# A change to a kernel

A Trainium2 kernel in raw Bass. Each change is traced through the code before it is run; then its result is given, and at the end why.

## The inputs

The reference program's inputs, by name, type and shape:

~~~text
x: float32 [2048, 128]
adj: int32 [2048, 2048]
L0_gnn_W: float32 [128, 128]
L0_gnn_b_W: float32 [128]
L0_gnn_a_vec: float32 [256]
L0_gnn_b_a: float32 [1]
L0_ffn_Wr: float32 [128, 64]
L0_ffn_br: float32 [64]
L0_ffn_W1: float32 [64, 128, 256]
L0_ffn_b1: float32 [64, 256]
L0_ffn_W2: float32 [64, 256, 128]
L0_ffn_b2: float32 [64, 128]
~~~

## The kernel

This version passes the check below. Parts that the changes do not touch are left out, as marked.

~~~python
from contextlib import ExitStack
import concourse.bass as bass
from concourse import mybir
def build(nc, x, adj, weights, biases, w1, b1, w2, b2, out):
    F32, BF16, I32, U32 = mybir.dt.float32, mybir.dt.bfloat16, mybir.dt.int32, mybir.dt.uint32
    ALU, ACT = mybir.AluOpType, mybir.ActivationFunctionType
    AX = mybir.AxisListType
    P = 128
    N, D = x.shape
    T = N // P
    E = b2.shape[0]
    HID = w2.shape[2] * P
    HB = HID // P
    TOPK = 2
    GRP = 4
    START = [0, 4, 8, 10, 12, 14, T]
    NG = len(START) - 1
    SIZE = [START[q + 1] - START[q] for q in range(NG)]
    SLOT = [0, GRP, 0, 2, GRP, GRP + 2]
    COUNTED = 2
    LAST = [START[q + 1] - 1 for q in range(NG)]
    PLACED = [(0, 0, 8), (0, 1, 9), (0, 2, 10), (0, 3, 11), (1, 4, 12), (1, 5, 13), (1, 6, 13), (1, 7, 14), (2, 8, 15), (2, 9, 15)]
    LNS = [(t, t + 2) for t in range(0, T - 2, 2)] + [(T - 2, T - 1), (T - 1, T)]
    CB = 4
    ROW = D + 2
    ID_COL, GATE_COL = D, D + 1
    NB = TOPK * N // P + 1
    NG2 = (NB + 1) // 2
    STRIDE = N + 2
    DUMP = TOPK * N
    PAIRS = NB + E - 1
    UH, UY, UG = 4, 2, 8
    UW, RING, LATE = 4, 48, 4
    PACK = 4
    WORDS = -(-PAIRS // PACK)
    TAB = PACK * WORDS
    assert TOPK * E == P and TAB <= P and NB <= 64 and E <= 64
    EPS = 1e-5
    SLOPE = 0.2
    PENALTY = 2.0 ** 53
    HIGHEST = 3.0e38
    MAGIC = 1.5 * 2.0 ** 23
    ROUND = (P - 1) / (2.0 * P)
    AHEAD = 3
    ctx = ExitStack()
    with ctx:
        def sb(name, shape, dt=F32):
            return ctx.enter_context(nc.sbuf_tensor(name, shape, dt))
        def sem(name):
            return ctx.enter_context(nc.semaphore(name))
        table = nc.dram_tensor("table", (E * STRIDE + TOPK * P, ROW), I32, kind="Internal").ap()
        result = nc.dram_tensor("result", (DUMP + E + TOPK * P, D), F32, kind="Internal").ap()
        HEAD = 8
        arena = sb("arena", [P, HEAD * HID + 12 * N + 2 * T])
        def carver(at):
            def carve(width, *dims):
                view = arena[:, at[0]:at[0] + width]
                at[0] += width
                return view
            return carve
# ... lines 61 to 65 left out
        z_r = carve(3 * N).rearrange("p (s n) -> p s n", s=3)
        pt_r = carve(2 * T * P).rearrange("p (s t i) -> p s t i", s=2, t=T)
# ... lines 68 to 75 left out
        hT = carve(UH * HB * P).rearrange("p (u b i) -> p u b i", u=UH, b=HB)
        b1p = carve(HB * TAB).rearrange("p (b i) -> p b i", b=HB)
        words = carve(2 * WORDS).bitcast(I32).rearrange("p (k i) -> p k i", k=2)[0:1, :, :]
        above, mask = (carve(TAB) for _ in range(2))
        w_later, w_here = (carve(NG2)[0:E, :] for _ in range(2))
        w_done = carve(NB)[0:E, :]
        in_block = carve(P)[0:E, :]
        gidx = carve(NG2).bitcast(I32)
        slot_id = carve(2 * NG2).bitcast(I32)
        slot_gate = carve(2 * NG2)
        rtab = carve(NB).bitcast(I32)[0:1, :]
        comb = carve(T * TOPK * E).rearrange("p (t k e) -> p t k e", t=T, k=TOPK)
        zl = xT_all[:, 0:TOPK * T * D].rearrange("p (k t d) -> p k t d", k=TOPK, t=T)
        xh, xhT = z_r[:, 1, :].rearrange("p (t d) -> p t d", t=T), z_r[:, 2, :]
        s8 = sb("s8", [P, T])
        xs = sb("xs", [P, T, D])
        w2s = sb("w2s", [P, RING, HB, D])
        rows_in = sb("rows_in", [P, NG2, 2, ROW])
        rows_out = rows_in[:, 0:T, :, :]
        x2T = sb("x2T", [P, GRP * P])
        a2rep, bwrep, a2w = (x2T[:, k * P:(k + 1) * P] for k in range(3))
        ident = sb("ident", [P, P])
        before = sb("before", [P, P], BF16)
        upto = sb("upto", [P, P], BF16)
        ones = sb("ones", [P, P], BF16)
        iota_p = sb("iota_p", [P, P])
        iota_i = sb("iota_i", [P, P], I32)
        iota_e, iota_b = iota_p[:, 0:E], iota_p[:, 0:NB]
        ones_f = sb("ones_f", [E, P])
        before_f, upto_f, upto_h = (sb(f"{k}_f", [E + 1, E]) for k in ("before", "upto", "upto_half"))
# ... lines 106 to 113 left out
        padrow = sb("padrow", [P, 1 + TOPK, ROW])
        first_row = sb("first_row", [E, 1])
        pad_at = sb("pad_at", [E, 1], I32)
        sidx = sb("sidx", [P, 1])
# ... lines 118 to 123 left out
        r_lo, r_hi, r_blk = (sb(f"r_{k}", [E + 1, TAB]) for k in ("lo", "hi", "blk"))
# ... lines 125 to 127 left out
        pidx = sb("pidx", [P, 1])
# ... lines 129 to 131 left out
        w_s, wt_s, wr_s = wts[:, 0:D], wts[:, D:2 * D + 1], wts[:, 2 * D + 1:2 * D + 1 + E]
# ... lines 133 to 135 left out
        hbias, br_s = bss[:, 0:D + 1], bss[:, D + 1:D + 1 + E]
# ... lines 137 to 162 left out
        bank = [ctx.enter_context(nc.psum_tensor(f"bank{i}", [P, 512], F32)) for i in range(8)]
        OB, M0, M1 = bank[4:6], bank[6], bank[7]
        LB, RB = [M0] * (NG - 1) + [bank[1]], [M1] * (NG - 1) + [bank[2]]
# ... lines 166 to 179 left out
        s_set = sem("s_set")
        s_rows = sem("s_rows")
# ... lines 182 to 185 left out
        s_pool = sem("s_pool")
# ... lines 187 to 192 left out
        s_xTs = sem("s_xTs")
        s_wa = sem("s_wa")
        s_was = sem("s_was")
        s_tr = sem("s_tr")
        s_trs = sem("s_trs")
        s_h = sem("s_h")
        s_hs = sem("s_hs")
        s_pen = sem("s_pen")
        s_z = sem("s_z")
        s_s8 = sem("s_s8")
# ... lines 203 to 225 left out
        s_cnt = sem("s_cnt")
# ... lines 227 to 266 left out
        def hp(p, b):
            return bank[2 * (p % 2) + b][:, 0:P]
        def yp(p):
            return bank[4 + p % UY][:, 0:D]
        def xp(b):
            return bank[6 + b % 2][:, 0:2 * P]
        def kept(q):
            return slice(SLOT[q], SLOT[q] + SIZE[q])
        def low(t):
            return low_r[:, t % 2, :]
        def load_words(engine, name, k, i0, i1):
            regs = [engine.alloc_register(f"{name}{i}") for i in range(i0, i1)]
            engine.load(regs, words[0:1, k, i0:i1])
            return [engine.snap(r, min_val=0, max_val=64 ** PACK - 1) for r in regs]
        def field(regs, p, most):
            return nc.s_assert_within(regs[p // PACK] // 64 ** (p % PACK) % 64, 0, most,
                                      skip_runtime_bounds_check_because="the table's numbers are in range by construction")
        def block_of(regs, p):
            return field(regs, p, NB - 1)
        def slot_of(regs, p):
            return field(regs, p, RING - 1)
# ... lines 288 to 325 left out
        def _(pool):
            def link(ins, n=[0]):
                n[0] += 1
                ins.then_inc(s_pl, 1)
                pool.wait_ge(s_pl, n[0])
            def load(t):
                if t >= 4:
                    pool.wait_ge(s_pen, t - 3)
                pool.dma_start(adj_r[:, t % 4, :], adj[t * P:(t + 1) * P, :]).then_inc(d_adj[t % 4], 16)
            pool.memset(expo[:, :], -0.5)
            link(pool.memset(ident[:, :], 0.0))
            pool.affine_select(out=ident[:, :], in_=ident[:, :], compare_op=ALU.not_equal, fill=1.0,
                               base=0, pattern=[[-1, P]], channel_multiplier=1).then_inc(s_const, 1)
            pool.memset(h[:, :, D + 1:D + 2], 1.0).then_inc(s_pool, 1)
            link(pool.memset(ones[:, :], 1.0))
            pool.affine_select(out=before[:, :], in_=ones[:, :], compare_op=ALU.is_gt, fill=0.0,
                               base=0, pattern=[[1, P]], channel_multiplier=-1).then_inc(s_pool, 1)
            pool.affine_select(out=upto[:, :], in_=ones[:, :], compare_op=ALU.is_ge, fill=0.0,
                               base=0, pattern=[[1, P]], channel_multiplier=-1).then_inc(s_pool, 1)
            pool.iota(iota_i[:, :], pattern=[[1, P]], base=0, channel_multiplier=0)
            pool.iota(ids[:, :, :], pattern=[[1, T], [N, TOPK]], base=0, channel_multiplier=T)
# ... lines 347 to 349 left out
            pool.tensor_copy(rows_out[:, :, :, ID_COL], ids[:, :, :])
            pool.memset(cnt[:, 0, :], 0.0).then_inc(s_pool, 1)
            load(0)
            for c in range(4):
# ... lines 354 to 362 left out
            def rstd_of(i):
                t0, t1 = LNS[i]
                pool.wait_ge(s_ve2, i + 1)
                pool.tensor_tensor(rstd2[:, t0:t1], ve2[:, t0:t1], expo[:, t0:t1], ALU.pow).then_inc(s_rstd2, 1)
                pool.wait_ge(s_rstd2, i + 1)
                pool.tensor_tensor(nm2[:, t0:t1], nm2[:, t0:t1], rstd2[:, t0:t1], ALU.mult).then_inc(s_nm2, 1)
            def counts(q):
                pool.wait_ge(s_both, q + 1)
                b = both[:, kept(q), :]
                acc = cnt[:, q, :]
                for g in range(SIZE[q] - 1):
                    link(pool.tensor_tensor(cnt_t[:, g % 2, :], acc, b[:, g, :], ALU.add))
                    acc = cnt_t[:, g % 2, :]
                pool.tensor_tensor(cnt[:, q + 1, :], acc, b[:, SIZE[q] - 1, :], ALU.add).then_inc(s_cnt, 1)
            def place(q, t):
                pool.wait_ge(s_pos, q + 1)
                for k in range(TOPK):
                    pool.indirect_dma_start(table[:, :], bass.IndirectOffsetOnAxis(pos[:, t, k:k + 1], 0),
                                            rows_out[:, t, k, :].bitcast(I32), None).then_inc(d_put, 16)
            load(4)
            pool.tensor_copy(before_f[0:E, :], before[0:E, 0:E])
# ... lines 384 to 395 left out
            for s in range(T):
                if s + 5 < T:
                    load(s + 5)
                if s >= 4 and s % 2 == 0:
                    rstd_of(s // 2 - 2)
                for q in range(COUNTED):
                    if s == LAST[q] + 4:
                        counts(q)
                for q, t, at in PLACED:
                    if s == at:
                        place(q, t)
            rstd_of(6)
            rstd_of(7)
            for t in (10, 11):
                place(3, t)
            rstd_of(8)
            for q in range(4, NG):
                for t in range(START[q], START[q + 1]):
                    place(q, t)
            pool.wait_ge(s_rows, 1)
            pool.wait_ge(s_pad, 1)
            pool.indirect_dma_start(table[:, :], bass.IndirectOffsetOnAxis(pad_at[:, 0:1], 0),
                                    padrow[0:E, 0, :].bitcast(I32), None).then_inc(d_put, 16)
            pool.wait_ge(s_gidx, 1)
            pool.wait_ge(d_tail, 16)
# ... lines 421 to 430 left out
            for b in range(NB):
# ... lines 432 to 435 left out
                else:
                    pairs_through = pool.value_load(rtab[:, b:b + 1], min_val=1, max_val=PAIRS)
                    pool.wait_ge(e_acc, pairs_through)
                    pool.nop(nofuse=True)
                    pool.tensor_scalar(y_all[:, b, :], y_all[:, b, :], slot_gate[:, b:b + 1], None, ALU.mult).then_inc(e_gated, 1)
                    pool.wait_ge(e_gated, b + 1)
                pool.indirect_dma_start(result[:, :], bass.IndirectOffsetOnAxis(slot_id[:, b:b + 1], 0),
                                        y_all[:, b, :], None).then_inc(e_put, 16)
        @block.scalar
        def _(act):
            act.dma_start(wts[:, :], weights).then_inc(d_wts, 16)
            act.dma_start(bss[:, :], biases.to_broadcast([P, D + 1 + E])).then_inc(d_bss, 16)
            act.wait_ge(d_wts, 16)
            act.activation(a2rep[:, :], a_s[:, 1:2].to_broadcast([P, P]), ACT.Copy)
            act.activation(bwrep[:, :], bw_c[:, 0:1].to_broadcast([P, P]), ACT.Copy)
            act.activation(a_sum[:, :], a_s[:, 0:1], ACT.Identity, bias=a_s[:, 1:2]).then_inc(s_prep, 1)
            def scale(c):
                act.wait_ge(s_nm, c + 1)
                for t in range(4 * c, 4 * c + 4):
                    ins = act.activation(xh[:, t, :], xs[:, t, :], ACT.Identity, bias=nm2[:, t:t + 1], scale=rstd[:, t:t + 1])
                ins.then_inc(s_norm, 1)
            def trow_evac(b):
                act.wait_ge(s_tr, b + 1)
                act.activation(trow[:, 512 * b:512 * b + 512], bank[b][:, :], ACT.Copy, scale=-1.0).then_inc(s_trs, 1)
            scale(0)
            act.wait_ge(s_wa, 1)
            act.wait_ge(d_bss, 16)
            act.activation(a2w[:, :], bank[4][:, 0:P], ACT.Copy)
            act.activation(wt_s[:, D:D + 1], bank[5][:, 0:1], ACT.Copy)
            act.activation(hbias[:, D:D + 1], bank[6][:, 0:1], ACT.Identity, bias=hbias[:, D:D + 1]).then_inc(s_was, 1)
            scale(1)
            scale(2)
            trow_evac(0)
            trow_evac(1)
            act.wait_ge(s_xT, 4)
            act.activation(xhT[:, 1536:2048], bank[3][:, :], ACT.Copy).then_inc(s_xT3, 1)
            trow_evac(2)
            trow_evac(3)
            def scores(t):
                if t in (0, 4):
                    act.wait_ge(s_s8, 1 + t // 4)
                act.wait_ge(s_z, t + 1)
                act.activation(r8[:, t:t + 1], tneg[:, t:t + 1], ACT.Relu, bias=s8[:, t:t + 1], scale=SLOPE - 1.0).then_inc(s_rv, 1)
                act.wait_ge(s_rv, t + 1)
                act.activation(c_lo[:, t:t + 1], tneg[:, t:t + 1], ACT.Identity, bias=r8[:, t:t + 1], scale=-SLOPE).then_inc(s_lo, 1)
                act.wait_ge(s_lo, t + 1)
                act.activation(low(t), z_r[:, t % 3, :], ACT.Identity, bias=c_lo[:, t:t + 1], scale=SLOPE).then_inc(s_low, 1)
            def evac(t):
                for b in range(4):
                    for q in range(NG):
                        if b == 2 and t == LAST[q] + 2:
                            route_a(q)
                    act.wait_ge(s_pt, 4 * t + b + 1)
                    if t >= 2:
                        act.wait_ge(s_o, t - 1)
                    act.activation(pt_r[:, t % 2, CB * b:CB * b + CB, :].rearrange("p c i -> p (c i)"),
                                   bank[b][:, :], ACT.Exp, scale=-1.0).then_inc(s_ea, 1)
            def norm(t):
                act.wait_ge(s_nm2, t // 2 + 1 if t < T - 1 else T // 2 + 1)
                act.activation(rows_out[:, t, :, 0:D],
                               xs[:, t, :].rearrange("p (k d) -> p k d", k=1).to_broadcast([P, TOPK, D]),
                               ACT.Identity, bias=nm2[:, t:t + 1], scale=rstd2[:, t:t + 1]).then_inc(s_row, 1)
            def route_a(q):
                act.wait_ge(s_x2t, q + 1)
                n = SIZE[q] * P
                act.activation(x2T[:, 0:n], LB[q][:, 0:n], ACT.Copy).then_inc(s_x2s, 1)
            def route_b(q):
                n = SIZE[q]
                act.wait_ge(s_gd, q + 1)
                act.activation(ge[:, 0:n], gd[:, 0:n], ACT.Exp).then_inc(s_ge, 1)
            for s in range(T):
                scores(s)
                if s == 1:
                    act.wait_ge(s_rows, 1)
                    act.dma_start(table[E * STRIDE:E * STRIDE + TOPK * P, :].rearrange("(p j) w -> p (j w)", j=TOPK),
                                  padrow[:, 1:1 + TOPK, :].rearrange("p j w -> p (j w)").bitcast(I32)).then_inc(d_tail, 16)
                if s >= 4 and s % 2 == 0:
                    norm(s - 4)
                    norm(s - 3)
                if s >= 1:
                    evac(s - 1)
                for q in range(NG):
                    if s == LAST[q] + 4:
                        route_b(q)
            norm(T - 4)
            norm(T - 3)
            evac(T - 1)
            norm(T - 2)
            route_b(4)
            norm(T - 1)
            route_a(5)
            route_b(5)
            for b0, b1_ in ((0, 16), (16, NB)):
                act.activation(y_all[:, b0:b1_, :],
                               ident[:, :].rearrange("p (b d) -> p b d", b=1).to_broadcast([P, b1_ - b0, D]), ACT.Copy, scale=0.0).then_inc(s_zero, 1)
            act.wait_ge(s_tp, 6)
            act.activation(b1p[:, :, :], b1_at.rearrange("p (b i) -> p b i", b=HB), ACT.Copy).then_inc(s_b1, 1)
            def x_evac(g):
                act.wait_ge(e_xt, g + 1)
                act.activation(xT_all[:, 2 * P * g:2 * P * g + 2 * P].rearrange("p (h j i) -> p h j i", h=2, j=2),
                               xp(g).rearrange("p (j h i) -> p h j i", h=2, j=2), ACT.Copy).then_inc(e_xts, 1)
            def relu(p):
                act.wait_ge(e_h, p + 1)
                act.activation(hT[:, p % UH, 0, :], hp(p, 0), ACT.Relu, bias=b1p[:, 0, p:p + 1]).then_inc(e_ha, 1)
            def fetch(p):
                if RING <= p < E and (p - RING) % LATE == 0:
                    act.wait_ge(d_late1[(p - RING) // LATE], 16)
                if p >= UW:
                    act.wait_ge(e_h, p - UW + 1)
                u = slot_of(slots, p)
                act.activation(w1u[:, p % UW, :], w1s[:, bass.ds(u, 1), :].rearrange("p e h -> p (e h)"), ACT.Copy).then_inc(e_w, 1)
            act.wait_ge(d_w1, 16 * (RING // HEAD))
            act.wait_ge(s_tab, 1)
# ... lines 549 to 560 left out
            for q in range(4):
                act.wait_ge(s_ct, q + 1)
                act.activation(combT[:, q * 512:q * 512 + 512], bank[q][:, :], ACT.Copy).then_inc(s_cts, 1)
        @block.vector
        def _(dve):
            chain = [0]
            def link(ins):
                chain[0] += 1
                ins.then_inc(s_dve, 1)
                dve.wait_ge(s_dve, chain[0])
            def stats(c):
                dve.wait_ge(d_x[c], 16)
                for t in range(4 * c, 4 * c + 4):
                    ins = dve.bn_stats(st[:, t, :], xs[:, t, :])
                link(ins)
                for t in range(4 * c, 4 * c + 4):
                    ins = dve.bn_aggr(mv[:, t, :], st[:, t, :])
                link(ins)
                dve.tensor_scalar(nm2[:, 4 * c:4 * c + 4], mv[:, 4 * c:4 * c + 4, 0], -1.0, None, ALU.mult)
                dve.tensor_scalar(ve[:, 4 * c:4 * c + 4], mv[:, 4 * c:4 * c + 4, 1], EPS, None, ALU.add).then_inc(s_stat, 1)
            def h_evac(c):
                dve.wait_ge(s_h, c + 1)
                dve.tensor_tensor(h[:, 2 * c:2 * c + 2, 0:D + 1],
                                  bank[4 + c % 4][:, 0:2 * (D + 1)].rearrange("p (t d) -> p t d", t=2),
                                  hbias[:, :].rearrange("p (t d) -> p t d", t=1).to_broadcast([P, 2, D + 1]),
                                  ALU.add).then_inc(s_hs, 1)
            def xT_evac(b):
                dve.wait_ge(s_xT, b + 1)
                dve.tensor_copy(xhT[:, 512 * b:512 * b + 512], bank[b][:, :]).then_inc(s_xTs, 1)
            dve.memset(ones_f[:, :], 1.0)
            dve.memset(wide[:, :], float(P))
            dve.memset(side[0:E, :], 1.0)
            dve.memset(side[E:E + 1, :], -float(P))
            for j in range(PACK):
                dve.memset(radix[0:E, j:j + 1], -(64.0 ** j))
                dve.memset(radix[E:E + 1, j:j + 1], 64.0 ** j)
            dve.memset(before_f[E:E + 1, :], 2.0 - P)
            dve.memset(upto_f[E:E + 1, :], 2.0 - P)
            dve.memset(upto_h[E:E + 1, :], 1.0 - P)
            dve.memset(edge[E:E + 1, :], 0.5 / P)
            dve.memset(half[:, :], 0.5)
            dve.memset(padrow[:, :, :], 0.0).then_inc(s_set, 1)
            for c in range(4):
                stats(c)
            def penalty(t):
                dve.wait_ge(d_adj[t % 4], 16 * (t // 4 + 1))
                if t >= 2:
                    dve.wait_ge(s_z, t - 1)
                dve.tensor_scalar(pen[:, t % 2, :], adj_r[:, t % 4, :], 0, PENALTY, ALU.is_le, ALU.mult).then_inc(s_pen, 1)
            def scores(t):
                if t == 0:
                    dve.wait_ge(s_trs, 4)
                if t >= 3:
                    dve.wait_ge(s_pt, 4 * (t - 2))
                dve.wait_ge(s_pen, t + 1)
                dve.tensor_tensor_reduce(out=z_r[:, t % 3, :], in0=pen[:, t % 2, :], in1=trow[:, :], scale=1.0,
                                         scalar=HIGHEST, op0=ALU.add, op1=ALU.min, accum_out=tneg[:, t:t + 1]).then_inc(s_z, 1)
            def leaky(t):
                dve.wait_ge(s_low, t + 1)
                z = z_r[:, t % 3, :]
                dve.scalar_tensor_tensor(z, z, tneg[:, t:t + 1], low(t), ALU.subtract, ALU.min).then_inc(s_lk, 1)
            def residual(t):
                dve.wait_ge(s_o, t + 1)
                dve.reciprocal(rinv[:, t:t + 1], OB[t % 2][:, D + 1:D + 2]).then_inc(s_ri, 1)
                dve.wait_ge(s_ri, t + 1)
                dve.scalar_tensor_tensor(xs[:, t, :], OB[t % 2][:, 0:D], rinv[:, t:t + 1], xs[:, t, :],
                                         ALU.mult, ALU.add).then_inc(s_x1, 1)
                dve.wait_ge(s_x1, t + 1)
                dve.bn_stats(st2[:, t, :], xs[:, t, :]).then_inc(s_st2, 1)
                dve.wait_ge(s_st2, t + 1)
                dve.bn_aggr(mv2[:, t, :], st2[:, t, :]).then_inc(s_mv2, 1)
                for i, (t0, t1) in enumerate(LNS):
                    if t == t1 - 1:
                        dve.wait_ge(s_mv2, t1)
                        dve.tensor_scalar(nm2[:, t0:t1], mv2[:, t0:t1, 0], -1.0, None, ALU.mult)
                        dve.tensor_scalar(ve2[:, t0:t1], mv2[:, t0:t1, 1], EPS, None, ALU.add).then_inc(s_ve2, 1)
            def top2(q):
                n = SIZE[q]
                dve.wait_ge(s_lgp, q + 1)
                dve.tensor_tensor(lg[:, 0:n, :], LB[q][:, 0:n * E].rearrange("p (g e) -> p g e", g=n),
                                  br_s[:, :].rearrange("p (g e) -> p g e", g=1).to_broadcast([P, n, E]), ALU.add).then_inc(s_lg, 1)
                dve.wait_ge(s_lg, q + 1)
                for g in range(n):
                    ins = dve.max(top8[:, g, :], lg[:, g, :])
                link(ins)
                dve.tensor_tensor(gd[:, 0:n], top8[:, 0:n, 1], top8[:, 0:n, 0], ALU.subtract).then_inc(s_gd, 1)
                for g in range(n):
                    ins = dve.max_index(idx8[:, g, :], top8[:, g, :], lg[:, g, :])
                link(ins)
                rows = slice(START[q], START[q + 1])
                link(dve.tensor_copy(idxf[:, rows, :], idx8[:, 0:n, 0:TOPK]))
                if q >= COUNTED:
                    dve.wait_ge(s_cnt, q // 2)
                link(dve.tensor_tensor(hot[:, :, kept(q), :],
                                       iota_e[:, :].rearrange("p (k g e) -> p k g e", k=1, g=1).to_broadcast([P, TOPK, n, E]),
                                       idxf[:, rows, :].rearrange("p g (k e) -> p k g e", e=1).to_broadcast([P, TOPK, n, E]), ALU.is_equal))
                dve.tensor_tensor(both[:, kept(q), :], hot[:, 0, kept(q), :], hot[:, 1, kept(q), :], ALU.add).then_inc(s_both, 1)
            def place(q):
                n = SIZE[q]
                rows = slice(START[q], START[q + 1])
                dve.wait_ge(s_ge, q + 1)
                link(dve.tensor_scalar(gs[:, 0:n], ge[:, 0:n], 1.0, None, ALU.add))
                link(dve.reciprocal(gate[:, 0, rows], gs[:, 0:n]))
                dve.tensor_tensor(gate[:, 1, rows], ge[:, 0:n], gate[:, 0, rows], ALU.mult).then_inc(s_gate, 1)
                dve.wait_ge(s_rk, q + 1)
                link(dve.tensor_tensor(rk[:, :, 0:n, :],
                                       RB[q][:, 0:n * E].rearrange("p (k g e) -> p k g e", k=1, g=n).to_broadcast([P, TOPK, n, E]),
                                       hot[:, :, kept(q), :], ALU.mult))
                link(dve.tensor_reduce(rank[:, :, 0:n], rk[:, :, 0:n, :], AX.X, ALU.add))
                dve.wait_ge(s_gate, q + 1)
                dve.tensor_copy(rows_out[:, rows, :, GATE_COL], gate[:, :, rows].rearrange("p k g -> p g k"))
                dve.scalar_tensor_tensor(pos[:, rows, :].rearrange("p g k -> p k g"), idxf[:, rows, :].rearrange("p g k -> p k g"), float(STRIDE),
                                         rank[:, :, 0:n], ALU.mult, ALU.add).then_inc(s_pos, 1)
            def base(q):
                dve.wait_ge(s_b2, q + 1)
                xq = xs[:, 4 * q:4 * q + 4, :].rearrange("p g d -> p (g d)")
                dve.tensor_tensor(xq, xq, bank[q][:, :], ALU.add).then_inc(s_base, 1)
            xT_evac(0)
            penalty(0)
            dve.wait_ge(s_nm, 4)
            for t in range(12, T):
                ins = dve.tensor_scalar(xh[:, t, :], xs[:, t, :], rstd[:, t:t + 1], nm2[:, t:t + 1], ALU.mult, ALU.add)
            ins.then_inc(s_norm3, 1)
            xT_evac(1)
            xT_evac(2)
            penalty(1)
            dve.wait_ge(s_was, 1)
            h_evac(0)
            h_evac(1)
            dve.wait_ge(s_hs, 2)
            dve.tensor_scalar(s8[:, 0:4], h[:, 0:4, D], 1.0 - SLOPE, None, ALU.mult).then_inc(s_s8, 1)
            scores(0)
            for c in range(2, 8):
                h_evac(c)
            dve.wait_ge(s_hs, 8)
            dve.tensor_scalar(s8[:, 4:T], h[:, 4:T, D], 1.0 - SLOPE, None, ALU.mult).then_inc(s_s8, 1)
            dve.wait_ge(s_pool, 4)
            dve.wait_ge(s_set, 1)
            dve.tensor_scalar(sidx[0:P // 2, :], pidx[0:P // 2, :], 2.0, None, ALU.mult)
            dve.tensor_scalar(sidx[P // 2:P, :], pidx[P // 2:P, :], 2.0, 1.0 - P, ALU.mult, ALU.add)
            for into in (r_lo, r_hi, r_blk):
                dve.tensor_copy(into[E:E + 1, :], iota_p[E:E + 1, 0:TAB])
            for k in range(1 + TOPK):
                ins = dve.tensor_scalar(padrow[:, k, ID_COL:ID_COL + 1], pidx[:, :], float(DUMP + (E + (k - 1) * P if k else 0)), None, ALU.add)
            ins.then_inc(s_rows, 1)
            for s in range(1, T):
                scores(s)
                if s + 1 < T:
                    penalty(s + 1)
                if s >= 3:
                    residual(s - 3)
                leaky(s - 1)
                for q in range(NG):
                    if s == LAST[q] + 4:
                        top2(q)
                    if s == LAST[q] + 5:
                        place(q)
            residual(T - 3)
            leaky(T - 1)
            residual(T - 2)
            place(3)
            top2(4)
            residual(T - 1)
            place(4)
            top2(5)
            place(5)
            c_e, side_e, w_e = (num[:, k:k + 1] for k in range(3))
            first_e, last_e, last_g = (mark[:, k:k + 1] for k in range(3))
            dve.wait_ge(s_tri, 1)
            dve.wait_ge(s_rows, 1)
            dve.wait_ge(s_tp, 1)
            dve.tensor_scalar(halves[:, :], M0[0:E, 0:1], 0.5, MAGIC, ALU.mult, ALU.add).then_inc(s_half, 1)
            dve.tensor_scalar(pad_at[:, :], M0[0:E, 0:1], first_row[:, :], None, ALU.add).then_inc(s_pad, 1)
            dve.wait_ge(s_half, 1)
            dve.tensor_scalar(edge[0:E, :], halves[:, :], MAGIC, 2.0 / P, ALU.subtract, ALU.mult).then_inc(s_edge, 1)
            dve.tensor_scalar(c_e, halves[:, :], 2.0, -2.0 * MAGIC, ALU.mult, ALU.add)
            dve.tensor_scalar(side_e, halves[:, :], 2.0, P - 2.0 * MAGIC, ALU.mult, ALU.add)
            dve.tensor_scalar(w_e, halves[:, :], -1.0, MAGIC + STRIDE // 2, ALU.mult, ALU.add).then_inc(s_num, 1)
            dve.wait_ge(s_tp, 2)
            dve.tensor_scalar(mark[:, :], ends, MAGIC, None, ALU.add).then_inc(s_mark, 1)
            dve.wait_ge(s_mark, 1)
            dve.wait_ge(s_num, 1)
# ... lines 743 to 746 left out
            dve.wait_ge(s_frac, 1)
            dve.tensor_scalar(in_block, part[:, :], frac[:, :], None, ALU.is_le).then_inc(s_where, 1)
            dve.tensor_scalar(r_blk[0:E, :], pair_of, last_e, None, ALU.is_gt)
            dve.tensor_scalar(r_slot[:, :], pair_of, last_e, turn_e[:, :], ALU.is_gt, ALU.mult).then_inc(s_step, 1)
            dve.wait_ge(s_step, 1)
            dve.tensor_scalar(r_lo[0:E, :], pair_of, last_e, side_e, ALU.is_gt, ALU.mult)
            dve.tensor_scalar(r_hi[0:E, :], pair_of, first_e, c_e, ALU.is_ge, ALU.mult)
            dve.scalar_tensor_tensor(r_hot[:, :], pair_of, first_e, r_blk[0:E, :], ALU.is_ge, ALU.subtract).then_inc(s_step, 1)
            dve.wait_ge(s_tp, 3)
            dve.tensor_tensor(gidx, M1[:, 0:NG2], slot_at, ALU.add).then_inc(s_gidx, 1)
            dve.scalar_tensor_tensor(rtab, iota_b[0:1, :], 1.0, M1[0:1, P:P + NB], ALU.add, ALU.add)
            dve.wait_ge(s_tp, 4)
            dve.tensor_copy(words, coded.rearrange("p (k i) -> p k i", k=2)).then_inc(s_tab, 1)
            dve.wait_ge(s_tp, 5)
            lo, hi = (sides[:, k * P:k * P + TAB] for k in range(2))
            dve.tensor_scalar(above, lo, sidx[:, :], None, ALU.is_le).then_inc(s_above, 1)
            dve.wait_ge(s_above, 1)
            dve.scalar_tensor_tensor(mask, hi, sidx[:, :], above, ALU.is_gt, ALU.mult).then_inc(s_mask, 1)
            dve.wait_ge(s_mask, 1)
            def relu(p):
                dve.wait_ge(e_h, p + 1)
                dve.tensor_scalar(hT[:, p % UH, 1, :], hp(p, 1), b1p[:, 1, p:p + 1], 0.0, ALU.add, ALU.max).then_inc(e_hb, 1)
            def gather(p, b):
                dve.wait_ge(e_y, p + 1)
                if p:
                    dve.wait_ge(e_acc, p)
                y = y_all[:, bass.ds(b, 1), :].rearrange("p b d -> p (b d)")
                dve.scalar_tensor_tensor(y, yp(p), mask[:, p:p + 1], y, ALU.mult, ALU.add).then_inc(e_acc, 1)
            dve.wait_ge(s_zero, 2)
            dve.wait_ge(s_tab, 1)
# ... lines 777 to 800 left out
            dve.wait_ge(e_acc, PAIRS)
            dve.tensor_scalar(y_all[:, NB - 1, :], y_all[:, NB - 1, :], slot_gate[:, NB - 1:NB], None, ALU.mult).then_inc(e_last, 1)
            for q in range(4):
                base(q)
            dve.wait_ge(s_base, 4)
            for c in range(2):
                dve.wait_ge(d_z[c], 16)
                ct = slice(8 * c, 8 * c + 8)
                dve.tensor_tensor(xs[:, ct, :], zl[:, 0, ct, :], xs[:, ct, :], ALU.add).then_inc(s_f1, 1)
            for c in range(4):
                dve.wait_ge(d_z[2 + c], 16)
                dve.wait_ge(s_f1, c // 2 + 1)
                ct = slice(4 * c, 4 * c + 4)
                dve.tensor_tensor(xs[:, ct, :], zl[:, 1, ct, :], xs[:, ct, :], ALU.add).then_inc(s_f2, 1)
        @block.tensor
        def _(pe):
            pe.wait_ge(s_prep, 1)
            pe.matmul(bank[4][:, 0:P], w_s[:, :], a2rep[:, :], start=True, stop=True)
            pe.matmul(bank[5][:, 0:1], w_s[:, :], a_s[:, 0:1], start=True, stop=True)
            pe.matmul(bank[6][:, 0:1], bwrep[:, :], a_sum[:, :], start=True, stop=True).then_inc(s_wa, 1)
            pe.wait_ge(s_const, 1)
            def turn_x(b):
                if b < 3:
                    pe.wait_ge(s_norm, b + 1)
                else:
                    pe.wait_ge(s_norm3, 1)
                for c in range(CB):
                    ins = pe.transpose(bank[b][:, P * c:P * c + P], xh[:, CB * b + c, :], ident[:, :])
                ins.then_inc(s_xT, 1)
            def xT_ready(b):
                if b < 3:
                    pe.wait_ge(s_xTs, b + 1)
                else:
                    pe.wait_ge(s_xT3, 1)
            def scores_row(b):
                xT_ready(b)
                pe.matmul(bank[b][:, :], a2w[:, :], xhT[:, 512 * b:512 * b + 512], start=True, stop=True).then_inc(s_tr, 1)
            def project(b):
                xT_ready(b)
                for c in (2 * b, 2 * b + 1):
                    if c >= 4:
                        pe.wait_ge(s_hs, c - 3)
                    for j in range(2):
                        t = 2 * c + j
                        ins = pe.matmul(bank[4 + c % 4][:, j * (D + 1):(j + 1) * (D + 1)], xhT[:, P * t:P * t + P],
                                        wt_s[:, :], start=True, stop=True)
                    ins.then_inc(s_h, 1)
            turn_x(0)
            turn_x(1)
            pe.wait_ge(s_was, 1)
            scores_row(0)
            turn_x(2)
            scores_row(1)
            project(0)
            turn_x(3)
            scores_row(2)
            scores_row(3)
            for b in range(1, 4):
                project(b)
            def turn(t):
                pe.wait_ge(s_lk, t + 1)
                for b in range(4):
                    if t == 0:
                        pe.wait_ge(s_trs, b + 1)
                    else:
                        pe.wait_ge(s_ea, 4 * (t - 1) + b + 1)
                    for c in range(CB):
                        j = CB * b + c
                        ins = pe.transpose(bank[b][:, P * c:P * c + P], z_r[:, t % 3, P * j:P * j + P], ident[:, :])
                    ins.then_inc(s_pt, 1)
            def attend(t):
                if t >= 2:
                    pe.wait_ge(s_x1, t - 1)
                for q in range(NG):
                    if t == LAST[q] + 2:
                        route_a(q)
                for j in range(T):
                    b = j // CB
                    for q in range(NG):
                        if j == T // 2 and t == LAST[q] + 2:
                            route_b(q)
                    if j % CB == 0:
                        pe.wait_ge(s_ea, 4 * t + b + 1)
                    ins = pe.matmul(OB[t % 2][:, 0:D + 2], pt_r[:, t % 2, j, :], h[:, j, :], start=(j == 0), stop=(j == T - 1))
                ins.then_inc(s_o, 1)
            def route_a(q):
                pe.wait_ge(s_row, START[q + 1])
                if q == NG - 1:
                    pe.wait_ge(s_ea, 4 * T)
                elif q >= 1:
                    pe.wait_ge(s_lg, q)
                for g in range(SIZE[q]):
                    ins = pe.transpose(LB[q][:, P * g:P * g + P], rows_out[:, START[q] + g, 0, 0:D], ident[:, :])
                ins.then_inc(s_x2t, 1)
            def route_b(q):
                pe.wait_ge(s_x2s, q + 1)
                for g in range(SIZE[q]):
                    ins = pe.matmul(LB[q][:, E * g:E * g + E], x2T[:, P * g:P * g + P], wr_s[:, :], start=True, stop=True)
                ins.then_inc(s_lgp, 1)
            def earlier(q):
                c = min(q, COUNTED)
                return [cnt[:, c, :]] + [both[:, SLOT[p] + j, :] for p in range(c, q) for j in range(SIZE[p])]
            def route_c(q):
                pe.wait_ge(s_both, q + 1)
                if q >= 1:
                    pe.wait_ge(s_cnt, min(q, COUNTED))
                    if q < NG - 1:
                        pe.wait_ge(s_pos, q)
                for g in range(SIZE[q]):
                    rows = [(before, both[:, SLOT[q] + g, :])]
                    rows += [(ones, c) for c in earlier(q)]
                    rows += [(ones, both[:, SLOT[q] + j, :]) for j in range(g)]
                    for n, (lt, r) in enumerate(rows):
                        ins = pe.matmul(RB[q][:, E * g:E * g + E], lt[:, :], r, start=(n == 0), stop=(n == len(rows) - 1))
                ins.then_inc(s_rk, 1)
            for s in range(T):
                turn(s)
                attend(s)
                for q in range(NG):
                    if s == LAST[q] + 3:
                        route_c(q)
            route_c(4)
            route_a(5)
            route_b(5)
            route_c(5)
            pe.wait_ge(s_set, 1)
            pe.wait_ge(s_rows, 1)
            total = earlier(NG)
            for n, c in enumerate(total):
                pe.matmul(M0[0:E, 0:1], c, ones[:, 0:1], start=(n == 0), stop=False)
            pe.matmul(M0[0:E, 0:1], ones_f[0:1, 0:E], half[:, :], start=False, stop=True).then_inc(s_tp, 1)
            pe.wait_ge(s_tri, 1)
            pe.wait_ge(s_edge, 1)
            pe.matmul(ends[:, 0:1], before_f[:, :], edge[:, :], start=True, stop=True)
            pe.matmul(ends[:, 1:2], upto_f[:, :], edge[:, :], start=True, stop=True)
            pe.matmul(ends[:, 2:3], upto_h[:, :], edge[:, :], start=True, stop=True).then_inc(s_tp, 1)
            pe.wait_ge(s_where, 1)
            pe.matmul(M1[:, 0:NG2], ones_f[:, :], w_later, start=True, stop=False)
            pe.matmul(M1[:, 0:NG2], in_block, w_here, start=False, stop=True)
            pe.matmul(M1[0:1, P:P + NB], ones_f[0:E - 1, 0:1], w_done[0:E - 1, :], start=True, stop=True).then_inc(s_tp, 1)
            pe.wait_ge(s_step, 1)
            for j in range(PACK):
# ... lines 943 to 950 left out
            pe.matmul(sides[:, P:P + TAB], side[:, :], r_hi[:, :], start=True, stop=False)
            pe.matmul(sides[:, P:P + TAB], wide[:, :], r_blk[0:E, :], start=False, stop=True).then_inc(s_tp, 1)
            for b in range(HB):
                ins = pe.matmul(b1_at[:, b * TAB:(b + 1) * TAB], b1_s[:, b * P:(b + 1) * P], r_hot[:, :], start=True, stop=True)
            ins.then_inc(s_tp, 1)
            def take(g):
                pe.wait_ge(e_g[g % UG], 16 * (g // UG + 1))
                if g >= 2:
                    pe.wait_ge(e_xts, g - 1)
                for j in range(2):
                    ins = pe.transpose(xp(g)[:, j * P:(j + 1) * P], rows_in[:, g, j, 0:D], ident[:, :])
                ins.then_inc(e_xt, 1)
            def up(p):
                pe.wait_ge(e_w, p + 1)
                pe.wait_ge(e_xts, min(p, NB - 1) // 2 + 1)
                if p >= 2:
                    pe.wait_ge(e_ha, p - 1)
                    pe.wait_ge(e_hb, p - 1)
                column = block_of(blocks, p) * P
                for b in range(HB):
                    ins = pe.matmul(hp(p, b), w1u[:, p % UW, P * b:P * b + P], xT_all[:, bass.ds(column, P)], start=True, stop=True)
                ins.then_inc(e_h, 1)
            def down(p):
                if RING <= p < E and (p - RING) % LATE == 0:
                    pe.wait_ge(d_late2[(p - RING) // LATE], 16)
                u = slot_of(slots, p)
                pe.wait_ge(e_ha, p + 1)
                pe.wait_ge(e_hb, p + 1)
                if p >= UY:
                    pe.wait_ge(e_acc, p - UY + 1)
                for b in range(HB):
                    ins = pe.matmul(yp(p), hT[:, p % UH, b, :], w2s[:, bass.ds(u, 1), b, :].rearrange("p e d -> p (e d)"),
                                    start=(b == 0), stop=(b == HB - 1))
                ins.then_inc(e_y, 1)
# ... lines 985 to 1012 left out
def kernel(**inputs):
# ... lines 1014 to 1033 left out
    aps = [nc.dram_tensor(f"in_{k}", v.shape, mybir.dt.from_np(v.dtype), kind="ExternalInput").ap() for k, v in arrays.items()]
    out = nc.dram_tensor("out", a["x"].shape, mybir.dt.float32, kind="ExternalOutput").ap()
# ... lines 1036 to 1039 left out
~~~

## The check

Each version is built for the chip and then run in the instruction-level simulator with its race detector on. The run must end, and the outputs must be finite and agree with the reference within bounds. A version can fail by a data race, a semaphore race, a deadlock, NaN or inf, wrong values, a read of memory that it has not written, or a refusal by the build. The simulator fills memory that was never written with NaN and refuses most reads of bytes that still belong to an earlier tile. The race detector takes semaphore waits and drains, with what follows from them, as order. Queue order serves between TensorE's matmuls and transposes, except in the row-tile case below; on another engine it does not order a compute instruction's write after an earlier compute instruction's read, whatever the distance. It also counts as data races, when nothing orders them, two engines on one PSUM bank and 32-partition quadrant, reads included; two matmuls from different row tiles of one tiling mode into one bank and quadrant; and two Pool instructions in which different Q7 cores both read or both write the same 16 partitions, the cores being counted from each operand's start partition. A wait on an engine's compute instruction covers its earlier compute instructions. Most reads of SBUF or PSUM bytes last written under another tensor's name are refused, padding included.

## Change 1, to the kernel above

~~~diff
--- before.py
+++ after.py
@@ -13,13 +13,13 @@
     HB = HID // P
     TOPK = 2
     GRP = 4
-    START = [0, 4, 8, 10, 12, 14, T]
+    START = [0, 4, 8, 10, 12, 14, 15, T]
     NG = len(START) - 1
     SIZE = [START[q + 1] - START[q] for q in range(NG)]
-    SLOT = [0, GRP, 0, 2, GRP, GRP + 2]
+    SLOT = [0, GRP, 0, 2, GRP, GRP + 2, GRP + 3]
     COUNTED = 2
     LAST = [START[q + 1] - 1 for q in range(NG)]
-    PLACED = [(0, 0, 8), (0, 1, 9), (0, 2, 10), (0, 3, 11), (1, 4, 12), (1, 5, 13), (1, 6, 13), (1, 7, 14), (2, 8, 15), (2, 9, 15)]
+    PLACED = [(0, 0, 8), (0, 1, 9), (0, 2, 10), (0, 3, 11), (1, 4, 12), (1, 5, 13), (1, 6, 13), (1, 7, 14), (2, 8, 15)]
     LNS = [(t, t + 2) for t in range(0, T - 2, 2)] + [(T - 2, T - 1), (T - 1, T)]
     CB = 4
     ROW = D + 2
@@ -86,7 +86,7 @@
         rtab = carve(NB).bitcast(I32)[0:1, :]
         comb = carve(T * TOPK * E).rearrange("p (t k e) -> p t k e", t=T, k=TOPK)
         zl = xT_all[:, 0:TOPK * T * D].rearrange("p (k t d) -> p k t d", k=TOPK, t=T)
-        xh, xhT = z_r[:, 1, :].rearrange("p (t d) -> p t d", t=T), z_r[:, 2, :]
+        xh, xhT = z_r[:, 1, :].rearrange("p (t d) -> p t d", t=T), pt_r[:, 1, :, :].rearrange("p t i -> p (t i)")
         s8 = sb("s8", [P, T])
         xs = sb("xs", [P, T, D])
         w2s = sb("w2s", [P, RING, HB, D])
@@ -405,6 +405,7 @@
                     if s == at:
                         place(q, t)
             rstd_of(6)
+            place(2, 9)
             rstd_of(7)
             for t in (10, 11):
                 place(3, t)
@@ -471,7 +472,21 @@
             act.activation(xhT[:, 1536:2048], bank[3][:, :], ACT.Copy).then_inc(s_xT3, 1)
             trow_evac(2)
             trow_evac(3)
+            def h_evac(c):
+                act.wait_ge(s_h, c + 1)
+                act.activation(h[:, 2 * c:2 * c + 2, 0:D + 1],
+                               bank[4 + c % 4][:, 0:2 * (D + 1)].rearrange("p (t d) -> p t d", t=2), ACT.Copy).then_inc(s_hs, 1)
+            def slope(t0, t1):
+                act.wait_ge(s_hs, t1 // 2)
+                act.activation(s8[:, t0:t1], h[:, t0:t1, D], ACT.Copy, scale=1.0 - SLOPE).then_inc(s_s8, 1)
+            h_evac(0)
+            h_evac(1)
+            slope(0, 4)
             def scores(t):
+                if t == 1:
+                    for c in range(2, 8):
+                        h_evac(c)
+                    slope(4, T)
                 if t in (0, 4):
                     act.wait_ge(s_s8, 1 + t // 4)
                 act.wait_ge(s_z, t + 1)
@@ -521,10 +536,12 @@
             norm(T - 3)
             evac(T - 1)
             norm(T - 2)
+            route_a(5)
             route_b(4)
             norm(T - 1)
-            route_a(5)
             route_b(5)
+            route_a(6)
+            route_b(6)
             for b0, b1_ in ((0, 16), (16, NB)):
                 act.activation(y_all[:, b0:b1_, :],
                                ident[:, :].rearrange("p (b d) -> p b d", b=1).to_broadcast([P, b1_ - b0, D]), ACT.Copy, scale=0.0).then_inc(s_zero, 1)
@@ -578,12 +595,6 @@
                 link(ins)
                 dve.tensor_scalar(nm2[:, 4 * c:4 * c + 4], mv[:, 4 * c:4 * c + 4, 0], -1.0, None, ALU.mult)
                 dve.tensor_scalar(ve[:, 4 * c:4 * c + 4], mv[:, 4 * c:4 * c + 4, 1], EPS, None, ALU.add).then_inc(s_stat, 1)
-            def h_evac(c):
-                dve.wait_ge(s_h, c + 1)
-                dve.tensor_tensor(h[:, 2 * c:2 * c + 2, 0:D + 1],
-                                  bank[4 + c % 4][:, 0:2 * (D + 1)].rearrange("p (t d) -> p t d", t=2),
-                                  hbias[:, :].rearrange("p (t d) -> p t d", t=1).to_broadcast([P, 2, D + 1]),
-                                  ALU.add).then_inc(s_hs, 1)
             def xT_evac(b):
                 dve.wait_ge(s_xT, b + 1)
                 dve.tensor_copy(xhT[:, 512 * b:512 * b + 512], bank[b][:, :]).then_inc(s_xTs, 1)
@@ -600,6 +611,15 @@
             dve.memset(edge[E:E + 1, :], 0.5 / P)
             dve.memset(half[:, :], 0.5)
             dve.memset(padrow[:, :, :], 0.0).then_inc(s_set, 1)
+            dve.wait_ge(s_pool, 4)
+            dve.wait_ge(s_set, 1)
+            dve.tensor_scalar(sidx[0:P // 2, :], pidx[0:P // 2, :], 2.0, None, ALU.mult)
+            dve.tensor_scalar(sidx[P // 2:P, :], pidx[P // 2:P, :], 2.0, 1.0 - P, ALU.mult, ALU.add)
+            for into in (r_lo, r_hi, r_blk):
+                dve.tensor_copy(into[E:E + 1, :], iota_p[E:E + 1, 0:TAB])
+            for k in range(1 + TOPK):
+                ins = dve.tensor_scalar(padrow[:, k, ID_COL:ID_COL + 1], pidx[:, :], float(DUMP + (E + (k - 1) * P if k else 0)), None, ALU.add)
+            ins.then_inc(s_rows, 1)
             for c in range(4):
                 stats(c)
             def penalty(t):
@@ -650,7 +670,7 @@
                 rows = slice(START[q], START[q + 1])
                 link(dve.tensor_copy(idxf[:, rows, :], idx8[:, 0:n, 0:TOPK]))
                 if q >= COUNTED:
-                    dve.wait_ge(s_cnt, q // 2)
+                    dve.wait_ge(s_cnt, min(q // 2, COUNTED))
                 link(dve.tensor_tensor(hot[:, :, kept(q), :],
                                        iota_e[:, :].rearrange("p (k g e) -> p k g e", k=1, g=1).to_broadcast([P, TOPK, n, E]),
                                        idxf[:, rows, :].rearrange("p g (k e) -> p k g e", e=1).to_broadcast([P, TOPK, n, E]), ALU.is_equal))
@@ -684,25 +704,7 @@
             xT_evac(1)
             xT_evac(2)
             penalty(1)
-            dve.wait_ge(s_was, 1)
-            h_evac(0)
-            h_evac(1)
-            dve.wait_ge(s_hs, 2)
-            dve.tensor_scalar(s8[:, 0:4], h[:, 0:4, D], 1.0 - SLOPE, None, ALU.mult).then_inc(s_s8, 1)
             scores(0)
-            for c in range(2, 8):
-                h_evac(c)
-            dve.wait_ge(s_hs, 8)
-            dve.tensor_scalar(s8[:, 4:T], h[:, 4:T, D], 1.0 - SLOPE, None, ALU.mult).then_inc(s_s8, 1)
-            dve.wait_ge(s_pool, 4)
-            dve.wait_ge(s_set, 1)
-            dve.tensor_scalar(sidx[0:P // 2, :], pidx[0:P // 2, :], 2.0, None, ALU.mult)
-            dve.tensor_scalar(sidx[P // 2:P, :], pidx[P // 2:P, :], 2.0, 1.0 - P, ALU.mult, ALU.add)
-            for into in (r_lo, r_hi, r_blk):
-                dve.tensor_copy(into[E:E + 1, :], iota_p[E:E + 1, 0:TAB])
-            for k in range(1 + TOPK):
-                ins = dve.tensor_scalar(padrow[:, k, ID_COL:ID_COL + 1], pidx[:, :], float(DUMP + (E + (k - 1) * P if k else 0)), None, ALU.add)
-            ins.then_inc(s_rows, 1)
             for s in range(1, T):
                 scores(s)
                 if s + 1 < T:
@@ -717,13 +719,15 @@
                         place(q)
             residual(T - 3)
             leaky(T - 1)
+            place(3)
             residual(T - 2)
-            place(3)
             top2(4)
             residual(T - 1)
             place(4)
             top2(5)
             place(5)
+            top2(6)
+            place(6)
             c_e, side_e, w_e = (num[:, k:k + 1] for k in range(3))
             first_e, last_e, last_g = (mark[:, k:k + 1] for k in range(3))
             dve.wait_ge(s_tri, 1)
@@ -842,8 +846,9 @@
                         pe.wait_ge(s_hs, c - 3)
                     for j in range(2):
                         t = 2 * c + j
-                        ins = pe.matmul(bank[4 + c % 4][:, j * (D + 1):(j + 1) * (D + 1)], xhT[:, P * t:P * t + P],
-                                        wt_s[:, :], start=True, stop=True)
+                        at = bank[4 + c % 4][:, j * (D + 1):(j + 1) * (D + 1)]
+                        pe.matmul(at, xhT[:, P * t:P * t + P], wt_s[:, :], start=True, stop=False)
+                        ins = pe.matmul(at, ones_f[0:1, :], hbias[0:1, :], start=False, stop=True)
                     ins.then_inc(s_h, 1)
             turn_x(0)
             turn_x(1)
@@ -851,11 +856,11 @@
             scores_row(0)
             turn_x(2)
             scores_row(1)
-            project(0)
             turn_x(3)
             scores_row(2)
             scores_row(3)
-            for b in range(1, 4):
+            pe.wait_ge(s_set, 1)
+            for b in range(4):
                 project(b)
             def turn(t):
                 pe.wait_ge(s_lk, t + 1)
@@ -877,7 +882,7 @@
                 for j in range(T):
                     b = j // CB
                     for q in range(NG):
-                        if j == T // 2 and t == LAST[q] + 2:
+                        if j == T // 4 and t == LAST[q] + 2:
                             route_b(q)
                     if j % CB == 0:
                         pe.wait_ge(s_ea, 4 * t + b + 1)
@@ -919,10 +924,13 @@
                 for q in range(NG):
                     if s == LAST[q] + 3:
                         route_c(q)
+            route_a(5)
             route_c(4)
-            route_a(5)
             route_b(5)
+            route_a(6)
+            route_b(6)
             route_c(5)
+            route_c(6)
             pe.wait_ge(s_set, 1)
             pe.wait_ge(s_rows, 1)
             total = earlier(NG)
~~~

### Trace

1. Hunks in order.
   - Constants: START gains 15, so NG=7 and SIZE=[4,4,2,2,2,1,1]; SLOT gains GRP+3; PLACED loses (2,9).
   - `xhT` moves from z_r slot 2 to pt_r slot 1.
   - Pool: `place(2, 9)` goes after `rstd_of(6)`.
   - ACT: gains `h_evac` and `slope` (h, s8, banks 4-7, s_hs, s_s8). Its tail gains group 6, and `route_a(5)` comes before `route_b(4)`.
   - DVE: loses `h_evac` and the s8 lines. The sidx/r_*/padrow block moves ahead of `stats`. The s_cnt wait is clamped. `place(3)` moves earlier and group 6 is added.
   - PE: `project` adds the bias by a K=1 matmul and runs after `scores_row(3)` and an s_set wait. `route_b` goes from j=8 to j=4. The tail is reordered.

2. Derived tables. LAST=[3,7,9,11,13,14,15]. LB is M0 for q=0..5 and bank 1 for q=6; RB is M1, then bank 2. Slots by group are 0-3, 4-7, 0-1, 2-3, 4-5, 6 and 7, so none passes 7. The in-loop triggers are LAST+2 (5,9,11,13,15), LAST+3 (6,10,12,14), LAST+4 (7,11,13,15) and LAST+5 (8,12,14). Group 4 therefore keeps route_a and route_b in the loop, and everything for groups 5 and 6 must sit in the tails. PE, ACT and DVE each list it once. Pool's `for q in range(4, NG)` reaches t=15, and 32 row placements remain in total.

3. xhT in pt_r slot 1: 16·128=2048 columns, the same width as before. Who overwrites it first? `evac(1)` on ACT, behind `act.wait_ge(s_pt, 4 * t + b + 1)` with value 5 for b=0. That increment belongs to PE's `turn(1)`, queued after all of `project`, and a PE wait covers earlier PE work. The DVE writes of xhT reached PE through s_xTs. `evac(0)` touches slot 0 only. DVE `scores(2)` may now fill z_r slot 2 with no tie to `project`, which no longer reads it. `scores(1)` overwrites xh in slot 1; `scores(0)` waited s_trs 4, which follows `scores_row(3)` and so `turn_x(3)`. Other arena views lie partly in left-out lines; the printed ones show no earlier user of pt_r.

4. Bias matmul: `pe.matmul(at, ones_f[0:1, :], hbias[0:1, :], start=False, stop=True)`. Shapes are stationary [1,128], moving [1,129], output [128,129], all F32. Writer of ones_f: a DVE memset before the s_set increment; PE waits s_set 1. Writers of hbias: the bss DMA and ACT's last activation with s_was, and PE waited s_was before `scores_row(0)`. For j=0, start then accumulate; j=1's start clears the bank's bits, as the Trainium skill's PSUM page describes, but j=0's sum is already complete and its data is not cleared. The two K sizes are different tiling modes, not two row tiles of one mode. The value is the old sum plus bias, including column D.

5. h evacuation on ACT. `project` c=0..3 writes banks 4-7; banks 4-6 had been read by ACT before s_was. c=4,5 wait s_hs 1,2, posted by `h_evac(0)` and `h_evac(1)` before ACT `scores(0)`. c=6 waits s_hs 3, which comes from `h_evac(2)` in ACT `scores(1)`. Can ACT get there? ACT `scores(0)` needs s_z 1; DVE `scores(0)` needs s_trs 4 and s_pen 1, neither of which needs `project`. Then `h_evac(2)` needs s_h 3, already posted. The cycle closes without a stall. `slope(0,4)` waits s_hs 2 and `slope(4,T)` waits 8, so ACT's read after its own write is waited for.

6. Removed DVE waits. Does PE still see complete h in `attend(0)`? It waits s_ea 1; `evac(0)` follows ACT `scores(1)`, hence all h_evacs, so banks 4 and 5 are free as well. The ones column of h came from Pool under s_pool: DVE now waits s_pool 4 earlier, and PE inherits it through s_lk. Dropping `dve.wait_ge(s_was, 1)` also drops DVE's route to d_bss, yet `top2` reads br_s. DVE's s_trs 4 comes from `trow_evac(3)`, queued after ACT's `wait_ge(d_bss, 16)`, so br_s is ordered.

7. The moved DVE block keeps both its waits. s_pool 4 counts h, before, upto and cnt, all ahead of Pool's first visible wait on other engines. The writers of pidx and iota_p are in left-out lines and cannot be confirmed; the wait guarding them is unchanged. padrow's writes follow the s_set wait. s_rows merely fires earlier.

8. `route_b` at j=4 in attend(t): it waits s_x2s q+1. ACT `route_a(q)` comes at b=2 of `evac(t)`, after exps b=0,1, which need only `turn(t)` (already issued) and attend(t-2). ACT's route_a needs PE route_a, issued at the start of attend(t). For t=5: rows 0..3 need `norm(3)`, emitted at ACT s=6 before `evac(5)`. No cycle. x2T is reread only after PE's next route_a.

9. Tail, run by hand.
   - DVE: residual(13), leaky(15), place(3). place(3) needs s_ge 4 (ACT s=15) and s_rk 4 (PE route_c(3) after attend(14)); both come before turn(15).
   - residual(14) lets Pool run `rstd_of(7)`; the inserted place(2,9) needs only s_pos 3 from DVE s=14. ACT norm(14) gives s_row 15.
   - top2(4) needs s_lgp 5 from attend(15). PE route_a(5) waits s_row 15 and s_lg 5: both met.
   - ACT route_a(5), then route_b(4) on s_gd 5. PE route_c(4) needs s_both 5 and s_pos 4; then route_b(5).
   - residual(15), Pool rstd_of(8), norm(15), s_row 16. DVE place(4) needs s_ge 5 and s_rk 5; top2(5) needs s_lgp 6. ACT route_b(5) takes s_gd 6, then route_a(6) needs s_x2t 7.
   - PE route_a(6) waits s_row 16 and s_ea 64; route_b(6); route_c(5) on s_both 6 and s_pos 5. DVE place(5), top2(6), PE route_c(6) on s_both 7, place(6). All of it drains.

10. Banks and buffers in that tail. Is bank 2 free for route_c(6)? s_ea 64 was awaited in PE's route_a(6). M1 for route_c(5): s_pos 5 means DVE has read group 4. M0 for `total`: s_both 7 follows DVE's lg read of group 5 in M0. gd in top2(6) follows place(5)'s s_ge 6, after ACT read it. The rewrite of both/hot slots 6 and 7 needs counts(1) done: the clamp gives s_cnt 2, the largest value ever posted; unclamped, q=6 would have asked for 3. route_c(1)'s reads of those slots ended before place(1)'s s_rk 2.

11. Counts. `earlier(6)` is cnt slot 2 plus slots 0..6, with slot 7 as group 6's own; `earlier(7)` adds slot 7. Every token tile enters once. The n=1 shapes only give the APs a size-one dim, and `rows` slices stay in range. For row 15, s_pos 7 stands behind route_c(6), itself behind s_row 16, so Pool's placement reads finished data.

12. Weighing. No certain fault appears. The riskiest new access is xhT sharing pt_r slot 1 with `evac(1)`, closed by `act.wait_ge(s_pt, 4 * t + b + 1)`, since that increment sits behind every `project` on PE. Next is the K=1 bias read of ones_f and hbias, closed by the s_set and s_was waits. What remains open is in left-out lines (Pool's pidx writer, other arena views). The forecast is that the check passes.

Verdict before the run: it passes the check (chance of passing: 86 in 100).

### Result

The version passed the check. It also gave the right result on a Trainium2 chip.

## Why change 1 passed

A near version failed with a data race:

~~~text
RaceCondition: Single-core race (core 0)
WRITE(arena) without proper synchronization with prior op READ(arena) which is PE instruction #32, but this WRITE is only synchronized with PE instructions through #31.
Prior Instruction I-5040 :  PE Matmult wait:S[s_xTs]>=2 out=[dt.float32@bank6_set:[[512, 128], [1, 129]]] in=[dt.float32@wts_set+128:[[324, 128], [1, 129]], dt.float32@arena_set+18944:[[26656, 128], [1, 128]]] start_tensor_calc=True stop_tensor_calc=False tile_size=(128, 128) tile_position=(0, 0) 
[cut]
~~~

From that version to this one:

~~~diff
--- before.py
+++ after.py
@@ -87,5 +87,5 @@
         comb = carve(T * TOPK * E).rearrange("p (t k e) -> p t k e", t=T, k=TOPK)
         zl = xT_all[:, 0:TOPK * T * D].rearrange("p (k t d) -> p k t d", k=TOPK, t=T)
-        xh, xhT = z_r[:, 1, :].rearrange("p (t d) -> p t d", t=T), z_r[:, 2, :]
+        xh, xhT = z_r[:, 1, :].rearrange("p (t d) -> p t d", t=T), pt_r[:, 1, :, :].rearrange("p t i -> p (t i)")
         s8 = sb("s8", [P, T])
         xs = sb("xs", [P, T, D])
~~~

The riskiest point is who overwrites `xhT` while PE `project` still reads it. The replaced line kept it in `z_r[:, 2, :]`, which DVE `scores(2)` fills. In the kernel before the change, DVE itself ran `h_evac(2)` to `h_evac(7)` before `scores(1)`, so it had waited `s_h` 8. Once `h_evac` moved to ACT, that protection went.

DVE's last link to PE before `scores(2)` is `leaky(0)` on `s_low` 1. ACT posts that after `h_evac(1)`, so it covers `project(0)` only. The message agrees: 3 opening matmuls, 16 transposes, 4 row matmuls and 8 in `project(0)` make 31. PE #32, waiting `s_xTs` 2 and writing bank 6 with stop False, is the first matmul of c=2. The message does not name the writer; DVE `scores(2)` is likely.

The differing line puts `xhT` in `pt_r[:, 1, :, :]`. Its next printed writer is `evac(1)`, held by `act.wait_ge(s_pt, 4 * t + b + 1)` at 5. That increment comes from `turn(1)`, queued after every `project`. The deciding rule, in the code and the message, is that a write needs a wait covering every earlier read by another engine.

The trace in hindsight. The forecast was right. Step 3 decided it, naming both the `s_pt` 5 wait and the `scores(2)` overwrite that the near version ran into.
Step 5, "`h_evac(2)` needs s_h 3, already posted": not guaranteed at that point; c=2 of `project` needs no `s_hs`, so the increment is reachable, and the near version's race rests on nothing ordering c=2 before the overwrite.
Step 9, "both come before turn(15)": only `route_c(3)`, for `s_rk` 4, is queued ahead of it; `s_ge` 4 is posted by ACT `route_b(3)`, which nothing orders against `turn(15)`. `place(3)` needs neither to wait on `turn(15)`, so the finding stands.
Steps 3 and 7 rested partly on left-out lines (other arena views, the writers of pidx and iota_p); the pass settles both for the checker.

To carry over. When PSUM evacuations move from one engine to another, list which later writes of the old engine relied on those waits to follow the matmuls' SBUF reads. Then check that each such buffer has a new wait covering the last read, or no longer shares those bytes.
